# Causal ReLU linear attention followed by four top-two mixture-of-experts layers

A Trainium2 kernel in raw Bass, and a series of changes to it. Each change is traced through the code, then its result is given.

The kernel handles 8192 tokens as 16 tiles of 512 and runs in two phases, each a block with one instruction stream per engine. The attention phase loads x, normalises it, forms the ReLU attention tile by tile and leaves the sum in `x1` and a normalised copy in `u`. The expert phase makes four passes over the tiles with 16 hidden chunks per step. In each step the tensor engine multiplies, the scalar engine applies Gelu, the vector engine adds up the expert outputs in `acc`, and the router work for the next tile runs in between. Inside a block, order between engines, and between most dependent instructions of one engine, comes from counting semaphores whose targets in the loops are computed from the tile or step index, and output tiles leave through the two buffers `fo[0]` and `fo[1]`.

## The inputs

The reference program's inputs, by name, type and shape:

~~~text
L0_attn_x: float32 [32, 256, 128]
L0_attn_wqkv: float32 [128, 384]
L0_attn_wo: float32 [128, 128]
L0_ffn_router_w: float32 [4, 128, 4]
L0_ffn_router_b: float32 [4, 4]
L0_ffn_ln_g: float32 [4, 4, 128]
L0_ffn_ln_b: float32 [4, 4, 128]
L0_ffn_w1: float32 [4, 4, 128, 512]
L0_ffn_b1: float32 [4, 4, 512]
L0_ffn_w2: float32 [4, 4, 512, 128]
L0_ffn_b2: float32 [4, 4, 128]
~~~

## The kernel

This version passes the check below. Parts that the changes do not touch are left out, as marked.

~~~python
import concourse.bass as bass
from concourse import mybir
from contextlib import ExitStack
F32 = mybir.dt.float32
F32R = mybir.dt.float32r
ALU = mybir.AluOpType
ACT = mybir.ActivationFunctionType
AX = mybir.AxisListType
ds = bass.ds
P = 128
BATCH, SEQ, D = 32, 256, 128
TOKENS = BATCH * SEQ
TILE = 512
NT = TOKENS // TILE
NB = TILE // P
HEADS, HD = 16, 8
G = 4
J = HEADS // G
L, E, F, FC = 4, 4, 512, 4
K = E * FC
EPS = 1e-5
TINY, NEVER = 1.2e-38, 3.0e38
HBUF = 4
LEAD = 3
def sandwich_kernel(nc, x, wqkv, wo, router_w, router_b, ln_g, ln_b, w1, b1, w2, b2, out):
    ctx = ExitStack()
    with ctx:
        def sb(name, shape, dt=F32, to=ctx):
            return to.enter_context(nc.sbuf_tensor(name, shape, dt))
        def sem(name):
            return ctx.enter_context(nc.semaphore(name))
# ... lines 32 to 49 left out
        s_pool0, s_pool1, s_pool2 = sem("pool_memset"), sem("pool_select"), sem("pool_bd")
        s_const = sem("constants_done")
        s_cols_ps, s_cols, s_b1_ps, s_b1f = sem("cols_psum"), sem("cols_ready"), sem("b1_psum"), sem("b1f_ready")
        s_w1g, s_whi, s_wlo = sem("w1_scaled"), sem("w_high"), sem("w_rest")
        s_rwp = sem("router_split")
        s_alone = sem("wait_alone")
        s_x = sem("x_in")
        a_bn, a_mv, a_rs, a_ve, a_xn = sem("a_bn"), sem("a_mv"), sem("a_rstd"), sem("a_ve"), sem("a_xn")
        a_xT_ps, a_xT = sem("a_xT_psum"), sem("a_xT")
        a_q_ps, a_k_ps, a_v_ps, a_kt_ps, a_kv_ps = (sem(f"a_{n}_psum") for n in ("q", "k", "v", "kt", "kv"))
        a_q, a_k, a_v, a_kt, a_kv = (sem(f"a_{n}") for n in ("q", "k", "v", "kt", "kv"))
        a_s_ps, a_s = sem("a_scores_psum"), sem("a_scores")
        a_nd = sem("a_num_den_psum")
        a_den, a_rec, a_y = sem("a_den"), sem("a_rec"), sem("a_y")
        a_o_ps, a_o = sem("a_o_psum"), sem("a_o")
        a_lno = sem("a_ln_o")
        a_x1 = sem("a_x1")
        a_u = sem("a_u")
        x_t = x.rearrange("(t s) n d -> t (s n) d", t=NT)
        x_t = x_t.rearrange("t (b p) d -> t p b d", p=P)
        out_t = out.rearrange("(t s) n d -> t (s n) d", t=NT).rearrange("t (b p) d -> t p b d", p=P)
        def blocks(ap):
            return ap.rearrange("p (b n) -> p b n", b=NB)
        att = ExitStack()
        with att:
            def asb(name, shape, dt=F32):
                return sb(name, shape, dt, att)
            def aps(name):
                return att.enter_context(nc.psum_tensor(name, [P, 512], F32))
            wqkv_sb, wo_sb = asb("wqkv_sb", [P, 3 * D]), asb("wo_sb", [P, D])
            causal = asb("causal", [P, P])
            headbd = asb("headbd", [P, P])
            jmask = asb("jmask", [P, J])
            onesj = asb("onesj", [P, J, 32])
            bn = asb("bn", [P, NB, 6])
            mv = asb("mv", [P, NB, 2])
            ve, rs = asb("ve", [P, NB]), asb("rs", [P, NB])
            xn = asb("xn", [P, TILE])
            xnT = asb("xnT", [P, TILE])
# ... lines 89 to 91 left out
            VX = J * (D + HD)
# ... lines 93 to 102 left out
            def own_heads(buf, b):
                v = buf[:, b, :].rearrange("p (j n) -> p j n", j=J)[:, :, 0:D]
                return v.rearrange("p j (g x) -> p j g x", g=G)[:, :, :, 0:HD]
            block = att.enter_context(nc.Block())
            @block.sync
            def _(sp):
                sp.dma_start(blocks(x1[:, 0:TILE]), x_t[0]).then_inc(s_x, 16)
                sp.dma_start(wqkv_sb[:], wqkv).then_inc(s_wqkv, 16)
                sp.dma_start(wo_sb[:], wo).then_inc(s_wqkv, 16)
                with sp.Fori(1, NT) as t:
                    sp.wait_ge(s_x, t * 16)
                    sp.dma_start(blocks(x1[:, ds(t * TILE, TILE)]), x_t[ds(t, 1)].rearrange("o p b d -> p (o b) d")).then_inc(s_x, 16)
                sp.dma_start(rows[0:64, :], b1.rearrange("l e (c p) -> (l e c) p", p=P)).then_inc(s_small, 16)
                sp.dma_start(rows[LNG:LNG + 16, :], ln_g.rearrange("l e h -> (l e) h")).then_inc(s_small, 16)
                sp.dma_start(rows[LNB:LNB + 16, :], ln_b.rearrange("l e h -> (l e) h")).then_inc(s_small, 16)
                sp.dma_start(rows[B2:B2 + 16, :], b2.rearrange("l e h -> (l e) h")).then_inc(s_small, 16)
                sp.dma_start(rw[:].rearrange("h (l e) -> h l e", l=L), router_w.rearrange("l h e -> h l e")).then_inc(s_small, 16)
                sp.dma_start(rb[:], router_b.rearrange("l e -> (l e)").partition_broadcast(P)).then_inc(s_small, 16)
                for l in range(L):
                    sp.dma_start(w1s[:, l * E * F:(l + 1) * E * F].rearrange("h (e f) -> h e f", e=E),
                                 w1[l].rearrange("e h f -> h e f")).then_inc(s_w1, 16)
                for e in range(E):
                    sp.dma_start(blocks(w2s[:, e * F:(e + 1) * F]),
                                 w2[0, e].rearrange("(c p) h -> p c h", p=P)).then_inc(s_w2, 16)
            @block.gpsimd
            def _(pool):
                g = nc.gpsimd
                g.memset(ident[:], 0.0)
                g.memset(causal[:], 1.0)
                g.memset(headbd[:], 1.0)
                g.memset(onesj[:], 0.0)
                g.memset(half[:], -0.5)
                g.memset(epsc[:], EPS)
                g.memset(onesf[:], 1.0)
                g.memset(order[:], 0.0).then_inc(s_pool0, 1)
                pool.wait_ge(s_pool0, 1)
                g.affine_select(out=ident[:], in_=ident[:], compare_op=ALU.not_equal, fill=1.0, base=0,
                                pattern=[[-1, P]], channel_multiplier=1)
                g.affine_select(out=causal[:], in_=causal[:], compare_op=ALU.is_ge, fill=0.0, base=0,
                                pattern=[[1, P]], channel_multiplier=-1)
                g.affine_select(out=headbd[:], in_=headbd[:], compare_op=ALU.is_ge, fill=0.0, base=0,
                                pattern=[[-HD, HEADS], [0, HD]], channel_multiplier=1).then_inc(s_pool1, 1)
                for j in range(J):
                    g.memset(onesj[:, j, HD * j:HD * (j + 1)], 1.0)
                for e in range(E):
                    g.memset(order[:, e * E + e:e * E + e + 1], NEVER)
                    if e < E - 1:
                        g.memset(order[:, e * E + e + 1:(e + 1) * E], TINY)
                pool.wait_ge(s_pool1, 1)
                g.affine_select(out=headbd[:], in_=headbd[:], compare_op=ALU.is_ge, fill=0.0, base=HD - 1,
                                pattern=[[HD, HEADS], [0, HD]], channel_multiplier=-1).then_inc(s_const, 1)
                def rstd(n):
                    pool.wait_ge(a_mv, n + 1)
                    g.tensor_tensor(ve[:], mv[:, :, 1], epsc[:], ALU.add).then_inc(a_ve, 1)
                    pool.wait_ge(a_ve, n + 1)
                    g.tensor_tensor(rs[:], ve[:], half[:], ALU.pow).then_inc(a_rs, 1)
                with pool.Fori(0, 3 * NT) as n:
                    rstd(n)
            def layer_norm_stats(dve, src, n):
                for b in range(NB):
                    last = nc.vector.bn_stats(bn[:, b, :], src(b))
                last.then_inc(a_bn, 1)
                dve.wait_ge(a_bn, n + 1).then_inc(s_alone, 1)
                for b in range(NB):
                    last = nc.vector.bn_aggr(mv[:, b, :], bn[:, b, :])
                last.then_inc(a_mv, 1)
                dve.wait_ge(a_rs, n + 1)
            def normed(dst, src, b):
                return nc.vector.tensor_scalar(dst, src, mv[:, b, 0:1], rs[:, b:b + 1], ALU.subtract, ALU.mult)
            @block.vector
            def _(dve):
                v = nc.vector
                def norm_x(t, n):
                    dve.wait_ge(s_x, t * 16 + 16).then_inc(s_alone, 1)
                    layer_norm_stats(dve, lambda b: x1[:, ds(t * TILE + b * P, P)], n)
                    for b in range(NB):
                        last = normed(xn[:, b * P:(b + 1) * P], x1[:, ds(t * TILE + b * P, P)], b)
                    last.then_inc(a_xn, 1)
                def spread_v(t, par):
                    dve.wait_ge(a_v_ps, t + 1)
                    for b in range(NB):
                        last = v.tensor_copy(own_heads(vx[par], b), ps_b[:, b * P:(b + 1) * P].rearrange(
                            "p (g j e) -> p j g e", g=G, j=J))
                    last.then_inc(a_v, 1)
                def state(t, par):
                    dve.wait_ge(a_kv_ps, t + 1)
                    dve.wait_ge(a_k, t + 1)
                    v.tensor_tensor(kvbd[par][:], ps_a[:, 256:512].rearrange("p (s n) -> p s n", s=2),
                                    headbd[:].unsqueeze(1).to_broadcast([P, 2, P]), ALU.mult)
                    for s in range(2):
                        last = v.tensor_scalar(ksbd[par][:, s, :], headbd[:], ksum[:, s:s + 1], None, ALU.mult)
                    last.then_inc(a_kv, 1)
                def mask(t, b, fresh=False):
                    if not fresh:
                        dve.wait_ge(a_nd, t * NB + b - 1)
                    for g in range(G):
                        dve.wait_ge(a_s_ps, t * 16 + b * G + g + 1)
                        v.tensor_tensor(sc[b % 2][:, g, :].rearrange("p (j n) -> p j n", j=J),
                                        ps_s[g][:].rearrange("p (j n) -> p j n", j=J),
                                        causal[:].unsqueeze(1).to_broadcast([P, J, P]), ALU.mult).then_inc(a_s, 1)
                def divide(t):
                    dve.wait_ge(a_nd, t * NB + NB)
                    v.tensor_scalar(den[:], ps_den[:], EPS, None, ALU.add).then_inc(a_den, 1)
                    dve.wait_ge(a_den, t + 1)
                    v.reciprocal(rec[:], den[:]).then_inc(a_rec, 1)
                    dve.wait_ge(a_rec, t + 1)
                    v.tensor_tensor(yT[:], ps_num[:], rec[:], ALU.mult).then_inc(a_y, 1)
                def finish(t, n):
                    dve.wait_ge(a_o_ps, t + 1)
                    layer_norm_stats(dve, lambda b: ps_b[:, b * P:(b + 1) * P], n)
                    for b in range(NB):
                        last = normed(on[:, b * P:(b + 1) * P], ps_b[:, b * P:(b + 1) * P], b)
                    last.then_inc(a_o, 1)
                    dve.wait_ge(a_o, t + 1)
                    xt = x1[:, ds(t * TILE, TILE)]
                    v.tensor_tensor(xt, xt, on[:], ALU.add).then_inc(a_x1, 1)
                    dve.wait_ge(a_x1, t + 1).then_inc(s_alone, 1)
                    layer_norm_stats(dve, lambda b: x1[:, ds(t * TILE + b * P, P)], n + 1)
                    for b in range(NB):
                        last = normed(u[:, ds(t * TILE + b * P, P)], x1[:, ds(t * TILE + b * P, P)], b)
                    last.then_inc(a_u, 1)
                for par in range(2):
                    last = v.memset(vx[par][:], 0.0)
                dve.wait_ge(s_const, 1)
                v.reduce_sum(jmask[:], headbd[:].rearrange("p (g j e) -> p j g e", g=G, j=J)[:, :, :, 0], axis=AX.X).then_inc(s_pool2, 1)
                norm_x(0, 0)
                spread_v(0, 0)
                state(0, 0)
                def body(t, par, prev, nxt, n):
                    mask(t, 0, not prev)
                    if prev:
                        divide(t - 1)
                    if nxt:
                        norm_x(t + 1, n)
                    mask(t, 1, not prev)
                    mask(t, 2)
                    mask(t, 3)
# ... lines 240 to 242 left out
                    if prev:
                        finish(t - 1, n + (1 if nxt else 0))
                body(0, 0, False, True, 1)
                body(1, 1, True, True, 2)
# ... lines 247 to 254 left out
            def _(act):
                a = nc.scalar
                def evacuate(t, par):
                    act.wait_ge(a_xT_ps, t + 1)
                    a.activation(xnT[:], ps_a[:], ACT.Identity).then_inc(a_xT, 1)
                    act.wait_ge(a_q_ps, t + 1)
                    a.activation(qT[par][:], ps_b[:], ACT.Relu)
                    for j in range(J):
                        last = a.activation(qx[par][:, j, :], ps_b[:], ACT.Relu, scale=jmask[:, j:j + 1])
                    last.then_inc(a_q, 1)
                    act.wait_ge(a_k_ps, t + 1)
                    for s in range(2):
                        c = s * SEQ
                        a.activation(kT[par][:, c:c + P], ps_a[:, c:c + P], ACT.Relu, accum_out=ksum[:, s:s + 1])
                        last = a.activation(kT[par][:, c + P:c + 2 * P], ps_a[:, c + P:c + 2 * P], ACT.Relu)
                    last.then_inc(a_k, 1)
                    act.wait_ge(a_kt_ps, t + 1)
                    a.activation(ktok[:].rearrange("p s n -> p (s n)"), ps_a[:, 0:256], ACT.Relu).then_inc(a_kt, 1)
                act.wait_ge(s_pool2, 1)
                evacuate(0, 0)
                def body(t, par):
                    act.wait_ge(a_nd, t * NB)
                    evacuate(t + 1, 1 - par)
                evacuate(1, 1)
                with act.Fori(1, NT // 2) as q:
                    body(q * 2 - 1, 1)
                    body(q * 2, 0)
            @block.tensor
            def _(pe):
                mm = nc.tensor.matmul
                def blk(b):
                    return slice(b * P, (b + 1) * P)
                def transposes(t):
                    pe.wait_ge(a_xn, t + 1)
                    for b in range(NB):
                        last = nc.tensor.transpose(ps_a[:, blk(b)], xn[:, blk(b)], ident[:])
                    last.then_inc(a_xT_ps, 1)
                def qk(t):
                    pe.wait_ge(a_xT, t + 1)
                    mm(ps_b[:], wqkv_sb[:, 0:D], xnT[:], start=True, stop=True).then_inc(a_q_ps, 1)
                    mm(ps_a[:], wqkv_sb[:, D:2 * D], xnT[:], start=True, stop=True).then_inc(a_k_ps, 1)
# ... lines 296 to 312 left out
                def scores(t, par, b, first):
                    for g in range(G):
                        r = slice(32 * g, 32 * g + 32)
                        if not first:
                            pe.wait_ge(a_s, t * 16 + b * G + g - G + 1)
                        mm(ps_s[g][:].rearrange("p (j n) -> p j n", j=J), kT[par][r, blk(b)], qx[par][r, :, blk(b)],
                           start=True, stop=True).then_inc(a_s_ps, 1)
                def num_den(t, par, b, first):
                    if not first and b == 0:
                        pe.wait_ge(a_y, t)
                    pe.wait_ge(a_s, t * 16 + b * G + G)
# ... lines 324 to 331 left out
                    for j in range(J):
                        for g in range(G):
                            r = slice(32 * g, 32 * g + 32)
                            s = sc[b % 2][:, g, blk(j)]
                            go = j == 0 and not carried
                            mm(ps_num[r, blk(b)], vx[par][:, b, j * D + 32 * g:j * D + 32 * g + 32], s, start=go, stop=j == J - 1, skip_group_check=True)
                    for j in range(J):
                        for g in range(G):
                            r = slice(32 * g, 32 * g + 32)
                            s = sc[b % 2][:, g, blk(j)]
                            go = j == 0 and not carried
                            last = mm(ps_den[r, blk(b)], onesj[:, j, :], s, start=go, stop=j == J - 1, skip_group_check=True)
                    last.then_inc(a_nd, 1)
                def project(t):
                    pe.wait_ge(a_y, t + 1)
                    for b in range(NB):
                        last = mm(ps_b[:, blk(b)], yT[:, blk(b)], wo_sb[:], start=True, stop=True)
                    last.then_inc(a_o_ps, 1)
                pe.wait_ge(s_const, 1)
                pe.wait_ge(s_wqkv, 32)
                transposes(0)
# ... lines 353 to 355 left out
                def body(t, par, prev, nxt):
                    scores(t, par, 0, not prev)
                    scores(t, par, 1, False)
                    num_den(t, par, 0, not prev)
                    if nxt:
                        pe.wait_ge(a_kv, t + 1)
                        transposes(t + 1)
                    scores(t, par, 2, False)
                    num_den(t, par, 1, not prev)
                    if nxt:
                        if prev:
# ... lines 367 to 369 left out
                    if nxt:
                        vk(t + 1)
                    num_den(t, par, 2, not prev)
                    if nxt:
                        kv(t + 1, 1 - par)
                    num_den(t, par, 3, not prev)
                    if prev:
                        project(t - 1)
# ... lines 378 to 390 left out
        yev = sem("y_read")
        yadd = sem("y_partly_summed")
        zfin = sem("y_summed")
        yT_ps, upd = sem("y_token_major_psum"), sem("u_updated")
        p_bn, p_mv, p_ve, p_rs, p_sd = (sem(f"p_{n}") for n in ("bn", "mv", "ve", "rstd", "std"))
        p_xh, p_xT_ps, p_xhi, p_xlo = (sem(f"p_{n}") for n in ("xhat", "xT_psum", "xT_high", "xT_rest"))
        p_lg_ps, p_nd, p_th, p_comb, p_sum = (sem(f"p_{n}") for n in ("logits_psum", "difference", "tanh", "comb", "combsum"))
        p_cT_ps, p_cT, p_cw, p_bc = (sem(f"p_{n}") for n in ("combT_psum", "combT", "comb_written", "comb_spread"))
        p_link = sem("p_router_chain")
        LINKS = 11
        c1h, c1, c2h, c2 = sem("w1_high"), sem("w1_split"), sem("w2_high"), sem("w2_split")
        f_bn, f_mv, f_ve, f_rs, f_n, f_o = (sem(f"f_{n}") for n in ("bn", "mv", "ve", "rstd", "norm", "sum"))
        f_out = [sem(f"f_out{n}") for n in range(2)]
        s_bias = sem("layer_bias")
        s_zero = sem("step_before_ready")
        comb_rows = nc.dram_tensor("comb_rows", [2, E * TILE], F32).ap()
        exp = ExitStack()
        with exp:
            def esb(name, shape, dt=F32):
                return sb(name, shape, dt, exp)
            def eps(name):
                return exp.enter_context(nc.psum_tensor(name, [P, 512], F32))
# ... lines 413 to 439 left out
            LG, CT = slice(0, NB * 2 * E), slice(128, 256)
            block = exp.enter_context(nc.Block())
            def steps(eng, step):
                with eng.Fori(0, L - 1) as l:
                    with eng.Fori(0, NT // 2 - 1) as q:
                        step(l, q * 2, 0)
                        step(l, q * 2 + 1, 1)
                    step(l, NT - 2, 0)
                    step(l, NT - 1, 1, end=True)
                step(L - 1, 0, 0)
                step(L - 1, 1, 1, fin=True)
                with eng.Fori(1, NT // 2 - 1) as q:
                    step(L - 1, q * 2, 0, fin=True)
                    step(L - 1, q * 2 + 1, 1, fin=True)
                step(L - 1, NT - 2, 0, fin=True)
                step(L - 1, NT - 1, 1, fin=True, nxt=False)
            @block.sync
            def _(sp):
                def spread(n, par):
                    sp.wait_ge(p_cT, n + 1)
                    sp.dma_start(comb_rows[par].rearrange("(r p) -> r p", p=P), combT[:]).then_inc(p_cw, 16)
                    sp.wait_ge(p_cw, n * 16 + 16)
                    sp.wait_ge(zfin, n)
                    sp.dma_start(cb[par][:].rearrange("p e n -> p (e n)"), comb_rows[par].partition_broadcast(P)).then_inc(p_bc, 16)
                def step(l, t, par, end=False, fin=False, nxt=True):
                    i = l * NT + t
                    if end:
                        sp.wait_ge(c2, l * E + E)
                        for e in range(E):
                            sp.dma_start(blocks(w2s[:, e * F:(e + 1) * F]),
                                         w2[ds(l + 1, 1), e].rearrange("o (c p) h -> p (o c) h", p=P)).then_inc(s_w2, 16)
                    if nxt:
                        spread(i + 1, 1 - par)
                    if fin:
                        sp.wait_ge(f_o, t)
                        sp.dma_start(out_t[ds(t - 1, 1)].rearrange("o p b d -> p (o b) d"), blocks(fo[1 - par][:])).then_inc(f_out[1 - par], 16)
                sp.wait_ge(s_zero, 1)
                spread(0, 0)
                steps(sp, step)
                sp.wait_ge(f_o, NT)
                sp.dma_start(out_t[NT - 1], blocks(fo[1][:])).then_inc(f_out[1], 16)
                sp.wait_ge(f_out[0], NT // 2 * 16)
                sp.wait_ge(f_out[1], NT // 2 * 16)
            @block.gpsimd
            def _(pool):
                g = nc.gpsimd
                def prepare(n):
                    pool.wait_ge(p_mv, n + 1)
                    g.tensor_tensor(ve[:], mv[:, :, 1], epsc[:], ALU.add).then_inc(p_ve, 1)
                    pool.wait_ge(p_ve, n + 1)
                    g.tensor_tensor(rs[:], ve[:], half[:], ALU.pow).then_inc(p_rs, 1)
                    pool.wait_ge(p_rs, n + 1)
                    g.tensor_tensor(sd[:], ve[:], rs[:], ALU.mult).then_inc(p_sd, 1)
                def finish(t):
                    pool.wait_ge(f_mv, t + 1)
                    g.tensor_tensor(fve[:], fmv[:, :, 1], epsc[:], ALU.add).then_inc(f_ve, 1)
                    pool.wait_ge(f_ve, t + 1)
                    g.tensor_tensor(frs[:], fve[:], half[:], ALU.pow).then_inc(f_rs, 1)
                def step(l, t, par, end=False, fin=False, nxt=True):
                    i = l * NT + t
                    if nxt:
                        prepare(i + 1)
                    if fin:
                        finish(t - 1)
                prepare(0)
                steps(pool, step)
                finish(NT - 1)
            @block.scalar
            def _(act):
                a = nc.scalar
                def gelu(l, i, k):
                    n = k % HBUF
                    act.wait_ge(s1, i * K + k + 1)
                    act.wait_ge(lo, i * K + k + 1)
                    a.activation(hg[n][:], ps_h[n][:], ACT.Gelu, bias=b1c[:, k:k + 1]).then_inc(gel, 1)
                def layer_bias(l):
                    a.activation(b1c[:], b1f[:, ds(l * K, K)], ACT.Identity).then_inc(s_bias, 1)
                    act.wait_ge(s_bias, l + 1)
                def high(i, k):
                    n = k % HBUF
                    act.wait_ge(gel, i * K + k + 1 + HBUF)
                    act.wait_ge(s2, i * K + k + 1)
                    a.activation(hh[n][:], hg[n][:], ACT.Identity).then_inc(hi, 1)
                def prep_x(n, par):
                    act.wait_ge(p_xT_ps, n + 1)
                    a.activation(xTh[par][:], ps_t[:], ACT.Identity).then_inc(p_xhi, 1)
                def prep_tanh(n):
                    act.wait_ge(p_nd, n + 1)
                    a.activation(th[:], ndiff[:], ACT.Tanh, scale=-0.5).then_inc(p_th, 1)
                def prep_combT(n):
                    act.wait_ge(p_cT_ps, n + 1)
                    if not isinstance(n, int) or n > 0:
                        act.wait_ge(p_cw, n * 16)
                    a.activation(combT[:], ps_r[0:E * NB, CT], ACT.Identity).then_inc(p_cT, 1)
                def split_w1(l, e):
                    a.activation(w1h[:, e * F:(e + 1) * F], w1s[:, ds(l * (E * F) + e * F, F)], ACT.Identity).then_inc(c1h, 1)
                def split_w2(l, e):
                    a.activation(w2h[:, e * F:(e + 1) * F], w2s[:, e * F:(e + 1) * F], ACT.Identity).then_inc(c2h, 1)
                def step(l, t, par, end=False, fin=False, nxt=True):
                    i = l * NT + t
                    for k in range(K):
                        if k < K - 1:
                            gelu(l, i, k + 1)
                        elif nxt:
                            if end:
                                act.wait_ge(gel, i * K + K + HBUF).then_inc(s_alone, 1)
                                layer_bias(l + 1)
                            gelu(l + 1 if end else l, i + 1, 0)
                        high(i, k)
                        if nxt and k == 8:
                            prep_x(i + 1, 1 - par)
                        if nxt and k == 13:
                            prep_tanh(i + 1)
                        if nxt and k == 15:
                            prep_combT(i + 1)
                        if end and k % FC == 1:
                            e = k // FC
                            act.wait_ge(s_w1g, L * E)
                            act.wait_ge(s1, i * K + (e + 1) * FC)
                            split_w1(l + 1, e)
                            if e:
                                if e == 1:
                                    act.wait_ge(s_w2, (l + 2) * (E * 16))
                                act.wait_ge(s2, i * K + e * FC + HBUF)
                                split_w2(l + 1, e - 1)
                    if end:
                        act.wait_ge(s2, i * K + K + HBUF)
                        split_w2(l + 1, E - 1)
                act.sem_inc(gel, HBUF)
                act.wait_ge(s_cols_ps, 1)
                a.activation(cols[:], ps_t[:, 0:112], ACT.Identity).then_inc(s_cols, 1)
# ... lines 571 to 581 left out
                steps(act, step)
            @block.vector
            def _(dve):
                v = nc.vector
                def rest(i, k):
                    n = k % HBUF
                    dve.wait_ge(hi, i * K + k + 1)
                    v.tensor_tensor(hl[n][:], hg[n][:], hh[n][:].bitcast(F32), ALU.subtract).then_inc(lo, 1)
                def combine(lcol, i, e, par):
                    dve.wait_ge(s2, i * K + (e + 1) * FC + HBUF)
                    if e == 0:
                        dve.wait_ge(p_bc, i * 16 + 16)
                        dve.wait_ge(yT_ps, i + 1)
                    v.scalar_tensor_tensor(acc[:] if e == 0 else z[:], ps_y[e % 2][:], cols[:, ds(lcol + e, 1)],
                                           cb[par][:, e, :], ALU.add, ALU.mult).then_inc(yev, 1)
                    if e:
                        dve.wait_ge(yev, i * E + e + 3)
                        dve.wait_ge(yadd, i * 2 + e - 1)
                        v.tensor_tensor(acc[:], acc[:], z[:], ALU.add).then_inc(yadd, 1)
                def update(l, i, tp, par):
                    dve.wait_ge(yT_ps, i + 1)
                    for b in range(NB):
                        ub = u[:, ds(tp * TILE + b * P, P)]
                        last = v.scalar_tensor_tensor(ub, ub, csum[par][:, b:b + 1], ps_t[:, b * P:(b + 1) * P], ALU.mult, ALU.add)
                    last.then_inc(upd, 1)
                def prep_stats(t, n):
                    for b in range(NB):
                        last = v.bn_stats(bn[:, b, :], u[:, ds(t * TILE + b * P, P)])
                    last.then_inc(p_bn, 1)
                def prep_aggr(n):
                    dve.wait_ge(p_bn, n + 1).then_inc(s_alone, 1)
                    for b in range(NB):
                        last = v.bn_aggr(mv[:, b, :], bn[:, b, :])
                    last.then_inc(p_mv, 1)
                def prep_norm(t, n):
                    dve.wait_ge(p_rs, n + 1)
                    for b in range(NB):
                        last = v.tensor_scalar(xh[:, b * P:(b + 1) * P], u[:, ds(t * TILE + b * P, P)], mv[:, b, 0:1],
                                               rs[:, b:b + 1], ALU.subtract, ALU.mult)
                    last.then_inc(p_xh, 1)
                def prep_rest(n, par):
                    dve.wait_ge(p_xhi, n + 1)
                    v.tensor_tensor(xTl[par][:], ps_t[:], xTh[par][:].bitcast(F32), ALU.subtract).then_inc(p_xlo, 1)
                def over_blocks(ap):
                    return ap.unsqueeze(1).to_broadcast([P, NB, E])
                def over_experts(ap):
                    return ap.unsqueeze(2).to_broadcast([P, NB, E])
                def link(n, k):
                    dve.wait_ge(p_link, n * LINKS + k)
# ... lines 631 to 659 left out
                    v.reduce_sum(ndiff[:], qq[:], axis=AX.X).then_inc(p_nd, 1)
                def router4(n, par):
                    dve.wait_ge(p_th, n + 1)
                    v.scalar_tensor_tensor(mm_[:], nb_[:], -0.5, over_experts(th[:]), ALU.mult, ALU.mult).then_inc(p_link, 1)
                    link(n, 11)
                    v.tensor_tensor(comb[:].rearrange("p e b -> p b e"), mm_[:], top2[:], ALU.add).then_inc(p_comb, 1)
                    dve.wait_ge(p_comb, n + 1)
                    v.reduce_sum(csum[par][:], comb[:].rearrange("p e b -> p b e"), axis=AX.X).then_inc(p_sum, 1)
                def rest_w1(l, e, n):
                    dve.wait_ge(c1h, n)
                    v.tensor_tensor(w1l[:, e * F:(e + 1) * F], w1s[:, ds(l * (E * F) + e * F, F)],
                                    w1h[:, e * F:(e + 1) * F].bitcast(F32), ALU.subtract).then_inc(c1, 1)
                def rest_w2(e, n):
                    dve.wait_ge(c2h, n)
                    v.tensor_tensor(w2l[:, e * F:(e + 1) * F], w2s[:, e * F:(e + 1) * F],
                                    w2h[:, e * F:(e + 1) * F].bitcast(F32), ALU.subtract).then_inc(c2, 1)
                def finish_stats(t, i):
                    dve.wait_ge(upd, i + 1).then_inc(s_alone, 1)
                    for b in range(NB):
                        last = v.bn_stats(fbn[:, b, :], u[:, ds(t * TILE + b * P, P)])
                    last.then_inc(f_bn, 1)
                    dve.wait_ge(f_bn, t + 1).then_inc(s_alone, 1)
                    for b in range(NB):
                        last = v.bn_aggr(fmv[:, b, :], fbn[:, b, :])
                    last.then_inc(f_mv, 1)
                def finish_sum(t, par):
                    dve.wait_ge(f_rs, t + 1)
                    for b in range(NB):
                        last = v.tensor_scalar(fn[:, b * P:(b + 1) * P], u[:, ds(t * TILE + b * P, P)], fmv[:, b, 0:1],
                                               frs[:, b:b + 1], ALU.subtract, ALU.mult)
                    last.then_inc(f_n, 1)
                    dve.wait_ge(f_n, t + 1)
                    if not isinstance(t, int) or t >= 2:
                        dve.wait_ge(f_out[par], t // 2 * 16)
                    v.tensor_tensor(fo[par][:], fn[:], x1[:, ds(t * TILE, TILE)], ALU.add).then_inc(f_o, 1)
                def step(l, t, par, end=False, fin=False, nxt=True):
                    i = l * NT + t
                    tp = (i + NT - 1) % NT
                    bcol = (i + NT - 1) // NT * E + B2 - E
                    tn, ln = (0, l + 1) if end else (t + 1, l)
                    for k in range(K):
                        rest(i, k)
                        if k == 1:
                            combine_last(bcol, i, 1 - par)
                        if k == 4:
                            update(l, i, tp, 1 - par)
                        if k in (5, 9, 13):
                            combine(l * E + B2, i, k // FC - 1, par)
                        if fin and k == 6:
                            finish_stats(t - 1, i)
                        if fin and k == 9:
                            finish_sum(t - 1, 1 - par)
                        if nxt:
                            if k == 2:
                                prep_stats(tn, i + 1)
                            if k == 3:
                                prep_aggr(i + 1)
                            if k == 6:
                                prep_norm(tn, i + 1)
                            if k == 8:
                                prep_rest(i + 1, 1 - par)
                            if k == 11:
                                router1(ln, i + 1)
                            if k == 12:
                                router2(i + 1)
                            if k == 13:
                                router3(i + 1)
                            if k == 14:
                                router4(i + 1, 1 - par)
                        if end and k % FC == 1:
                            e = k // FC
                            rest_w1(l + 1, e, l * E + E + e + 1)
                            if e:
                                rest_w2(e - 1, l * E + E + e)
                    if end:
                        rest_w2(E - 1, l * E + 2 * E)
                def combine_last(bcol, i, par):
                    dve.wait_ge(s2, i * K + HBUF)
                    v.scalar_tensor_tensor(z[:], ps_y[1][:], cols[:, ds(bcol + E - 1, 1)], cb[par][:, E - 1, :],
                                           ALU.add, ALU.mult).then_inc(yev, 1)
                    dve.wait_ge(yev, i * E + 2)
                    dve.wait_ge(yadd, i * 2)
                    v.tensor_tensor(acc[:], acc[:], z[:], ALU.add).then_inc(zfin, 1)
                dve.sem_inc(lo, HBUF)
                dve.sem_inc(yev, 1)
                dve.wait_ge(s_small, 6 * 16)
                rwv = rw[:].rearrange("p (l e) -> p l e", l=L)
                rpv = rwp[:].rearrange("p (l h e) -> p l h e", l=L, h=2)
                v.tensor_copy(rpv[:, :, 0, :], rwv).then_inc(s_whi, 1)
                dve.wait_ge(s_whi, 1)
                v.tensor_tensor(rpv[:, :, 1, :], rwv, rpv[:, :, 0, :].bitcast(F32), ALU.subtract).then_inc(s_rwp, 1)
                v.memset(acc[:], 0.0)
                v.memset(cb[1][:, E - 1, :], 0.0)
                v.memset(csum[1][:], 1.0)
                v.memset(ps_y[1][:], 0.0).then_inc(s_zero, 1)
                dve.wait_ge(s_b1_ps, 1)
                v.tensor_copy(cs[:], ps_r[:, 64:80])
                v.tensor_tensor(b1f[:], ps_r[:, 0:64], cols[:, 0:64], ALU.add).then_inc(s_b1f, 1)
                for n in range(L * E):
                    w = w1s[:, n * F:(n + 1) * F]
                    v.tensor_scalar(w, w, cols[:, LNG + n:LNG + n + 1], None, ALU.mult).then_inc(s_w1g, 1)
                prep_stats(0, 0)
                prep_aggr(0)
# ... lines 763 to 778 left out
            def _(pe):
                mm = nc.tensor.matmul
                def blk(b):
                    return slice(b * P, (b + 1) * P)
                def first(i, k, par):
                    n = k % HBUF
# ... lines 785 to 801 left out
                def y_tokens(i):
                    pe.wait_ge(zfin, i + 1)
                    for b in range(NB):
                        last = nc.tensor.transpose(ps_t[:, blk(b)], acc[:, blk(b)], ident[:])
                    last.then_inc(yT_ps, 1)
                def prep_x(n):
                    pe.wait_ge(p_xh, n + 1)
                    for b in range(NB):
                        last = nc.tensor.transpose(ps_t[:, blk(b)], xh[:, blk(b)], ident[:])
                    last.then_inc(p_xT_ps, 1)
                def prep_logits(l, n, par):
                    pe.wait_ge(p_xlo, n + 1)
                    if not isinstance(n, int) or n > 0:
                        pe.wait_ge(p_cT, n)
                    w = rwp[:, ds(l * 2 * E, 2 * E)]
# ... lines 817 to 821 left out
                def prep_combT(n):
                    pe.wait_ge(p_comb, n + 1)
                    nc.tensor.transpose(ps_r[0:E * NB, CT], comb[:].rearrange("p e b -> p (e b)"), ident[:]).then_inc(p_cT_ps, 1)
                def step(l, t, par, end=False, fin=False, nxt=True):
                    i = l * NT + t
                    ln = l + 1 if end else l
                    pe.wait_ge(c1, l * E + E)
                    pe.wait_ge(c2, l * E + E - 1)
                    for k in range(K):
                        if k < K - LEAD:
                            first(i, k + LEAD, par)
                        elif nxt:
                            if end and k == K - LEAD:
                                pe.wait_ge(c1, l * E + E + 1)
                            first(i + 1, k + LEAD - K, 1 - par)
                        if k == K - FC:
                            pe.wait_ge(c2, l * E + E)
                        second(i, k)
                        if k == 3:
                            y_tokens(i)
                        if nxt:
                            if k == 7:
                                pe.wait_ge(upd, i + 1)
                                prep_x(i + 1)
                            if k == 10:
                                prep_logits(ln, i + 1, 1 - par)
                            if k == 15:
                                prep_combT(i + 1)
                pe.sem_inc(s2, HBUF)
                pe.wait_ge(s_small, 6 * 16)
                nc.tensor.transpose(ps_t[:, 0:112], rows[:], ident[0:112, 0:112]).then_inc(s_cols_ps, 1)
                pe.wait_ge(s_cols, 1)
                pe.wait_ge(s_w1, L * 16)
                for n in range(L * E):
                    for c in range(FC):
                        mm(ps_r[:, n * FC + c:n * FC + c + 1], w1s[:, n * F + c * P:n * F + (c + 1) * P],
                           cols[:, LNB + n:LNB + n + 1], start=True, stop=True)
                mm(ps_r[:, 64:80], onesf[:], rw[:], start=True, stop=True).then_inc(s_b1_ps, 1)
                prep_x(0)
                pe.wait_ge(s_b1f, 1)
# ... lines 862 to 868 left out
_INS = ['L0_attn_x', 'L0_attn_wqkv', 'L0_attn_wo', 'L0_ffn_router_w', 'L0_ffn_router_b', 'L0_ffn_ln_g', 'L0_ffn_ln_b',
        'L0_ffn_w1', 'L0_ffn_b1', 'L0_ffn_w2', 'L0_ffn_b2']
_OUT = (BATCH, SEQ, D)
def kernel(**inputs):
# ... lines 873 to 878 left out
    for name in _INS:
        a = _np.ascontiguousarray(inputs[name])
        arrays[f"in_{name}_dram"] = a
        args.append(nc.dram_tensor(f"in_{name}_dram", a.shape, _mybir.dt.from_np(a.dtype), kind="ExternalInput").ap())
    args.append(nc.dram_tensor("out_0_dram", _OUT, F32, kind="ExternalOutput").ap())
    sandwich_kernel(nc, *args)
    r = _run(nc, [arrays], core_ids=[0])
    return r.results[0]["out_0_dram"]
~~~

## The check

Each version is built for the chip and then run in the instruction-level simulator with its race detector on. The run must end, and the outputs must be finite and agree with the reference within bounds. A version can fail by a data race (a PSUM bank conflict among them), a semaphore race, a deadlock, NaN or inf, wrong values, a read of memory that it has not written, or a refusal by the build. The simulator fills memory that was never written with NaN and refuses most reads of bytes that still belong to an earlier tile.

## Change 1, to the kernel above

~~~diff
--- before.py
+++ after.py
@@ -473,13 +473,15 @@
                     if fin:
                         sp.wait_ge(f_o, t)
                         sp.dma_start(out_t[ds(t - 1, 1)].rearrange("o p b d -> p (o b) d"), blocks(fo[1 - par][:])).then_inc(f_out[1 - par], 16)
+                sp.sem_inc(f_out[0], 16)
+                sp.sem_inc(f_out[1], 16)
                 sp.wait_ge(s_zero, 1)
                 spread(0, 0)
                 steps(sp, step)
                 sp.wait_ge(f_o, NT)
                 sp.dma_start(out_t[NT - 1], blocks(fo[1][:])).then_inc(f_out[1], 16)
-                sp.wait_ge(f_out[0], NT // 2 * 16)
-                sp.wait_ge(f_out[1], NT // 2 * 16)
+                sp.wait_ge(f_out[0], NT // 2 * 16 + 16)
+                sp.wait_ge(f_out[1], NT // 2 * 16 + 16)
             @block.gpsimd
             def _(pool):
                 g = nc.gpsimd
@@ -689,8 +691,7 @@
                                                frs[:, b:b + 1], ALU.subtract, ALU.mult)
                     last.then_inc(f_n, 1)
                     dve.wait_ge(f_n, t + 1)
-                    if not isinstance(t, int) or t >= 2:
-                        dve.wait_ge(f_out[par], t // 2 * 16)
+                    dve.wait_ge(f_out[par], t // 2 * 16 + 16)
                     v.tensor_tensor(fo[par][:], fn[:], x1[:, ds(t * TILE, TILE)], ALU.add).then_inc(f_o, 1)
                 def step(l, t, par, end=False, fin=False, nxt=True):
                     i = l * NT + t
@@ -738,10 +739,11 @@
                     v.scalar_tensor_tensor(z[:], ps_y[1][:], cols[:, ds(bcol + E - 1, 1)], cb[par][:, E - 1, :],
                                            ALU.add, ALU.mult).then_inc(yev, 1)
                     dve.wait_ge(yev, i * E + 2)
-                    dve.wait_ge(yadd, i * 2)
+                    dve.wait_ge(yadd, i * 2 + 1)
                     v.tensor_tensor(acc[:], acc[:], z[:], ALU.add).then_inc(zfin, 1)
                 dve.sem_inc(lo, HBUF)
                 dve.sem_inc(yev, 1)
+                dve.sem_inc(yadd, 1)
                 dve.wait_ge(s_small, 6 * 16)
                 rwv = rw[:].rearrange("p (l e) -> p l e", l=L)
                 rpv = rwp[:].rearrange("p (l h e) -> p l h e", l=L, h=2)
~~~

The change starts `f_out[0]`, `f_out[1]` and `yadd` with an increment of 16, 16 and 1, and rewrites the waits in `finish_sum`, at the end of the sync block and in `combine_last`. Two things are to be checked: whether `finish_sum` writes `fo[par]` only after the earlier store from that buffer has completed, and whether each add into `acc` in `combine` waits for the add before it.

`finish_sum` now waits for `t // 2 * 16 + 16` on `f_out[par]`. Before tile t its buffer has had t // 2 stores of 16 each, on top of the starting 16. Tiles 0 and 1 need 16, present without a store; tile 2 needs 32, the start plus the store of tile 0. Each store is issued behind `f_o`, hence behind its own sum, so one buffer never has two stores in flight. The count means completed stores, and eight of them give the closing 144.

In `combine` at `e` = 2 the `yadd` target is 2i + 1, already reached by the start and 2i earlier adds. The line above it, `dve.wait_ge(yev, i * E + e + 3)`, needs 4i + 5: start 1, four per earlier step, `combine_last`, and `e` = 0, 1, 2. The last of these is the product into `z`, queued behind the `e` = 1 add on a strict FIFO engine, so that add is done. At `e` = 1, 4i + 4 covers the `e` = 0 write of `acc`, which itself waits through `yT_ps` and `zfin` for the add of `combine_last`. `combine_last` needs 2i + 1, exactly the start plus 2i adds.

Verdict: it passes the check.

Result: the version passed the check.

## Change 2, on top of change 1

~~~diff
--- before.py
+++ after.py
@@ -598,7 +598,7 @@
                                            cb[par][:, e, :], ALU.add, ALU.mult).then_inc(yev, 1)
                     if e:
                         dve.wait_ge(yev, i * E + e + 3)
-                        dve.wait_ge(yadd, i * 2 + e - 1)
+                        dve.wait_ge(yadd, i * 2 + e)
                         v.tensor_tensor(acc[:], acc[:], z[:], ALU.add).then_inc(yadd, 1)
                 def update(l, i, tp, par):
                     dve.wait_ge(yT_ps, i + 1)
~~~

The change raises the count that `combine` waits for on `yadd` from `i * 2 + e - 1` to `i * 2 + e`. Two things are to be checked: whether increments issued earlier bring `yadd` to that count for `e` of 1 and 2 in every step, and whether the count is reached only after the preceding add into `acc` has completed.

`yadd` starts at 1 through `dve.sem_inc(yadd, 1)`, and the adds of `combine` at `e` = 1 and `e` = 2 raise it by 2 per step. When step i reaches `e` = 1, the 2i adds of earlier steps stand ahead of it on the vector stream, and the target 2i + 1 equals the start plus those adds. At `e` = 2 the target 2i + 2 needs one more, the `e` = 1 add issued four chunks earlier in the same step. For i = 0 the targets are 1 and 2. Every increment that is needed comes from an instruction ahead of its wait, so both counts are reached.

Each count leaves no surplus. At `e` = 2 it cannot stand at 2i + 2 until the `e` = 1 add has made its increment, which fires on completion. At `e` = 1, for i > 0, it needs the last `yadd` add of step i - 1. The add of `combine_last` came between; it raises `zfin`, `y_tokens` waits for that, and the `e` = 0 product waits for `yT_ps`. That product into `acc` is covered by `yev` at 4i + 4. Each add follows the one before it.

Verdict: it passes the check.

Result: the version passed the check.

## Change 3, on top of change 2

~~~diff
--- before.py
+++ after.py
@@ -743,7 +743,6 @@
                     v.tensor_tensor(acc[:], acc[:], z[:], ALU.add).then_inc(zfin, 1)
                 dve.sem_inc(lo, HBUF)
                 dve.sem_inc(yev, 1)
-                dve.sem_inc(yadd, 1)
                 dve.wait_ge(s_small, 6 * 16)
                 rwv = rw[:].rearrange("p (l e) -> p l e", l=L)
                 rpv = rwp[:].rearrange("p (l h e) -> p l h e", l=L, h=2)
~~~

The change removes the vector engine's initial increment of `yadd` by 1 and leaves the waits on `yadd` in `combine` and `combine_last` as they stand. Two things are to be checked: whether `yadd` can reach `i * 2 + 1` when `combine_last` first waits for it, and whether the adds issued before each wait in `combine` suffice to bring `yadd` to `i * 2 + e`.

In step 0 the vector engine issues `rest(0, 0)` and `rest(0, 1)` and then, at `k == 1`, `combine_last` with i = 0. Its wait on `s2` is met by `pe.sem_inc(s2, HBUF)`. Its product raises `yev` from 1 to 2, which meets `dve.wait_ge(yev, i * E + 2)`. Next stands `dve.wait_ge(yadd, i * 2 + 1)`, a wait for 1. `yadd` is at 0, and the add that raises it belongs to `combine` with `e` = 1, called at `k == 9` of this same step, behind the wait on the same in-order stream. The wait needs an instruction that it holds back.

The other engines then run dry. `prep_aggr(1)` at `k == 3` never raises `p_mv`, so the pool stops in `prepare`, the router never runs for the next tile, and the sync engine stops on `p_cT` in `spread`.

In `combine` at `e` = 1 the wait needs 2i + 1 with only 2i adds ahead, and at `e` = 2 it needs 2i + 2 with 2i + 1 ahead. Both are one short, a second fault, but `k == 1` comes before `k == 9`, so `combine_last` blocks first.

Verdict: it deadlocks.

Result: the version deadlocked.

~~~text
DeadlockException: Deadlock detected!
simulate(): machine quiescent with 21 timeline(s) still parked — deadlock:
  core 0 I-2436: parked on SemWait { wait: SyncWait { sync_type: semaphore, id: 171, ant_name: Some("p_combT"), wait_mode: sem_ge_reg, wait_value: None, wait_reg: Some("SP_tmp_2433") }, receive_overhead_ns: 0 }
  core 0 I-2621: parked on SemWait { wait: SyncWait { sync_type: semaphore, id: 157, ant_name: Some("p_mv"), wait_mode: sem_ge_reg, wait_value: None, wait_reg: Some("Pool_tmp_2618") }, receive_overhead_ns: 35 }
  core 0 I-2623: parked on DeviceAcquire { device: Engine { engine: Pool, component: WAIT_STAGE }, role: OTHER, parts: DeviceParts { mask: 65535, mode: 0 } }
  core 0 I-2625: parked on DeviceAcquire { device: Engine { engine: Pool, component: WAIT_STAGE }, role: OTHER, parts: DeviceParts { mask: 65535, mode: 0 } }
[cut]
~~~
